# A change to a kernel

A Trainium2 kernel in raw Bass. Each change is traced through the code before it is run; then its result is given, and at the end why.

## The inputs

The reference program's inputs, by name, type and shape:

~~~text
L0_attn_a_hidden_states: float32 [1, 1024, 512]
L0_attn_a_w_qkv: float32 [768, 512]
L0_attn_a_b_qkv: float32 [768]
L0_attn_a_w_dense: float32 [512, 512]
L0_attn_a_b_dense: float32 [512]
L0_attn_b_Wqkv: float32 [512, 384]
L0_attn_b_bqkv: float32 [384]
L0_attn_b_Wo: float32 [128, 512]
L0_attn_b_bo: float32 [512]
L0_ffn_W_up: float32 [512, 512]
L0_ffn_gate_w: float32 [4, 512]
L0_ffn_expert_bias: float32 [4]
L0_ffn_lora_A: float32 [4, 8, 512]
L0_ffn_lora_B: float32 [4, 512, 8]
L1_attn_a_Wq: float32 [512, 4096]
L1_attn_a_bq: float32 [4096]
L1_attn_a_Wk: float32 [512, 1024]
L1_attn_a_bk: float32 [1024]
L1_attn_a_Wv: float32 [512, 1024]
L1_attn_a_bv: float32 [1024]
L1_attn_a_Wo: float32 [4096, 512]
L1_attn_a_bo: float32 [512]
L1_attn_b_w_qkv: float32 [768, 512]
L1_attn_b_b_qkv: float32 [768]
L1_attn_b_w_dense: float32 [512, 512]
L1_attn_b_b_dense: float32 [512]
L1_ffn_gate_w: float32 [16, 512]
L1_ffn_bias: float32 [16]
L1_ffn_Wg: float32 [16, 256, 512]
L1_ffn_Wu: float32 [16, 256, 512]
L1_ffn_Wd: float32 [16, 512, 256]
L1_ffn_Sg: float32 [256, 512]
L1_ffn_Su: float32 [256, 512]
L1_ffn_Sd: float32 [512, 256]
~~~

## The kernel

This version passes the check below. Parts that the changes do not touch are left out, as marked.

~~~python
from collections import Counter
from contextlib import ExitStack, contextmanager
import concourse.bass as bass
from concourse import mybir
ALU = mybir.AluOpType
ACT = mybir.ActivationFunctionType
F32 = mybir.dt.float32
F32R = mybir.dt.float32r
BF16 = mybir.dt.bfloat16
U32 = mybir.dt.uint32
AX_X = mybir.AxisListType.X
P = 128
T = 1024
# ... lines 14 to 16 left out
HALF = T // 2
BLK = HALF // P
# ... lines 19 to 21 left out
NH, NKV, HD = 32, 8, 16
GH = NH // NKV
# ... lines 24 to 26 left out
D = 128
SCALE = float(D) ** -0.5
NE0, RANK = 4, 8
ZR = NE0 * RANK
NE, INNER, TOPK = 16, 256, 4
# ... lines 32 to 39 left out
def stage(nc, name):
    sems = []
    with ExitStack() as scope:
        def sb(n, shape, dt=F32, at=scope):
            return at.enter_context(nc.sbuf_tensor(f"{name}_{n}", shape, dt))
        def sem(n):
            sems.append(nc.alloc_semaphore(f"{name}_{n}"))
            return sems[-1]
# ... lines 48 to 50 left out
class Shared:
    def __init__(self, nc, ctx):
        def sb(name, shape, dt=F32):
            return ctx.enter_context(nc.sbuf_tensor(name, shape, dt))
        self.x = sb("x", [P, NT, H])
        self.ident, self.ident_b = sb("ident", [P, P]), sb("ident_b", [P, P], BF16)
        self.ones = sb("ones", [P, H])
        self.mask_b = sb("mask_b", [P, P], BF16)
        self.stats = sb("stats", [P, NT, 6])
# ... lines 60 to 62 left out
        self.pair = [ctx.enter_context(nc.psum_tensor(f"pair{i}", [P, 2 * HALF], F32)) for i in range(2)]
# ... lines 64 to 66 left out
class SmallExperts:
    def __init__(self, nc, scope):
        def sb(name, shape):
            return scope.enter_context(nc.sbuf_tensor(f"lora_{name}", shape, F32))
        self.w, self.ga = sb("w", [P, KC, H]), sb("ga", [P, KC, NE0 + ZR])
        self.bm, self.ebias = sb("bm", [P, H]), sb("ebias", [P, NE0])
        self.loaded, self.b_loaded = nc.alloc_semaphore("lora_loaded"), nc.alloc_semaphore("lora_b_loaded")
        self.filled = nc.alloc_semaphore("lora_filled")
class OneHead:
    def __init__(self, nc, scope, d):
        def sb(name, shape):
            return scope.enter_context(nc.sbuf_tensor(f"one_{name}", shape, F32))
# ... lines 79 to 81 left out
        self.w_loaded, self.loaded = nc.alloc_semaphore("one_w_loaded"), nc.alloc_semaphore("one_loaded")
    def load(self, sp):
        sp.dma_start(self.w[:, :, :], self.d["L0b_w"]).then_inc(self.w_loaded, 16)
        sp.dma_start(self.bq[:, :], self.d["L0b_bqk"]).then_inc(self.loaded, 16)
        sp.dma_start(self.bv[:, :], self.d["L0b_bv"].partition_broadcast(P)).then_inc(self.loaded, 16)
        sp.dma_start(self.wo[:, :], self.d["L0b_wo"]).then_inc(self.loaded, 16)
        sp.dma_start(self.bo[:, :], self.d["L0b_bo"].partition_broadcast(P)).then_inc(self.loaded, 16)
class Normalisation:
    def __init__(self, sb, sem, depth=2):
# ... lines 91 to 96 left out
def ln_stats(dve, g, n, moments_known=False):
    moments = 0 if moments_known else NT
    if not moments_known:
        for t in range(NT):
            dve.bn_stats(g.stats[:, t, :], g.x[:, t, :]).then_inc(n.step, 1)
    for t in range(NT):
        if not moments_known:
            dve.wait_ge(n.step, NT)
        dve.bn_aggr(n.mv[:, t, :], g.stats[:, t, :]).then_inc(n.step, 1)
    dve.wait_ge(n.step, moments + NT)
    dve.tensor_scalar_add(n.veps[:, :], n.mv[:, :, 1], EPS).then_inc(n.step, 1)
    dve.wait_ge(n.std_ready, 1)
    dve.reciprocal(n.rstd[:, :], n.std[:, :]).then_inc(n.step, 1)
    dve.wait_ge(n.step, moments + NT + 2)
def ln_root(act, n, moments_known=False):
    act.wait_ge(n.step, (0 if moments_known else NT) + NT + 1)
    act.activation(n.std[:, :], n.veps[:, :], ACT.Sqrt).then_inc(n.std_ready, 1)
def ln_row(dve, g, n, t):
    if t >= n.depth:
        dve.wait_ge(n.turned, t - n.depth + 1)
    dve.tensor_scalar(n.xn[:, t % n.depth, :], g.x[:, t, :], n.mv[:, t, 0:1], n.rstd[:, t:t + 1],
                      ALU.subtract, ALU.mult).then_inc(n.row_ready, 1)
# ... lines 119 to 121 left out
        mm = pe.transpose(g.bank(4 + t % 2)[:, k * P:(k + 1) * P], n.xn[:, t % n.depth, k * P:(k + 1) * P], g.ident[:, :])
# ... lines 123 to 125 left out
def output_bias(pool, g, n, bd, loaded, count, biased):
    pool.wait_ge(loaded, count)
    for t in range(NT):
        pool.wait_ge(n.row_ready, t + 1)
        pool.tensor_tensor(g.x[:, t, :], g.x[:, t, :], bd[:, :], ALU.add).then_inc(biased, 1)
def constants(nc, g, d):
    with stage(nc, "const") as (sb, sem):
        done = sem("done")
        loaded = sem("loaded")
        with nc.Block() as block:
            @block.sync
            def _(sp):
                sp.dma_start(g.x[:, :, :], d["x"]).then_inc(loaded, 16)
                sp.wait_ge(loaded, 16)
            @block.gpsimd
            def _(pool):
                pool.memset(g.ident[:, :], 0.0).then_inc(done, 1)
                pool.memset(g.mask_b[:, :], 0.0).then_inc(done, 1)
                pool.memset(g.ones[:, :], 1.0).then_inc(done, 1)
                pool.wait_ge(done, 3)
                pool.affine_select(out=g.ident[:, :], in_=g.ident[:, :], compare_op=ALU.not_equal, fill=1.0,
                                   base=0, pattern=[[-1, P]], channel_multiplier=1).then_inc(done, 1)
                pool.affine_select(out=g.mask_b[:, :], in_=g.mask_b[:, :], compare_op=ALU.is_ge, fill=BIG,
                                   base=0, pattern=[[-1, P]], channel_multiplier=1).then_inc(done, 1)
                pool.wait_ge(done, 5)
                pool.tensor_copy(g.ident_b[:, :], g.ident[:, :]).then_inc(done, 1)
# ... lines 152 to 162 left out
FILLS, GROUPS = fills(), groups()
NF, NG = len(FILLS), len(GROUPS)
NF0 = sum(f[0] < BLK for f in FILLS)
NU = NG * GH
GROUPS_BEFORE = (0, sum(c == 0 for c, _ in GROUPS), NG)
def first_query(c, kt):
    return max(0, kt - BLK * c) * P
# ... lines 170 to 203 left out
FIRST_FILLS = [("F", 0, n) if token == "f" else ("R", 0, 0) for token, n in opening16("PE") if token in "fr"]
def projected(rest):
# ... lines 206 to 211 left out
        if n >= 1 and first:
            out.append(first.pop(0))
    out += first[:2] + [("T", NKV - 1, 1)] + first[2:4]
    out += [("Y", BLK), *first[4:], ("Y", BLK + 1)]
# ... lines 216 to 221 stand in the diff
    for kv in range(NKV):
        count = Counter()
        for token in " ".join(ORDER16).split():
            n = count[token]
            count[token] += 1
            if token == "s":
                out.append(("S", kv, n))
            elif token == "f" and kv + 1 < NKV:
                out.append(("F", kv + 1, n))
            elif token == "r" and kv + 1 < NKV:
                out.append(("R", kv + 1, 0))
            elif token == "x" and kv + 1 < NKV:
# ... lines 234 to 238 left out
            elif token == "w" and (kv or n >= 2):
                out.append(("W", *divmod(weighed // 2, NG), weighed % 2))
# ... lines 241 to 247 left out
    at = out.index(("T", NKV - 1, 0)) + 1
    return out[:at] + projected(out[at:] + [("W", NKV - 1, NG - 1, 0), ("W", NKV - 1, NG - 1, 1)])
STEPS16 = steps16()
BANK16, BEFORE16 = {}, {}
def banks16():
    last = {}
    loop = [s for s in STEPS16 if s[0] in "FRTY" or s[0] == "Z" and s[2] == 0]
# ... lines 255 to 266 left out
class Heads16:
    def __init__(self, sb, sem):
        self.xT = sb("xT", [P, KC, T])
        self.w = sb("w", [P, KC, QKV])
        self.bias = sb("bias", [P, QKV])
# ... lines 272 to 274 left out
        self.bd = sb("bd", [P, H])
        self.v = sb("v", [P, NT, NKV, HD])
# ... lines 277 to 279 left out
        self.qkT = sb("qkT", [P, NQK, T], BF16)
# ... lines 281 to 290 left out
        self.probsT = sb("probsT", [P, 2, GH, 2 * HALF])
# ... lines 292 to 296 left out
        self.tables_loaded, self.out_loaded = sem("tables_loaded"), sem("out_loaded")
# ... lines 298 to 300 left out
        self.fill_ready, self.fill_read, self.least_ready = sem("fill_ready"), sem("fill_read"), sem("least_ready")
        self.parts_ready, self.seen_ready, self.probs_ready = sem("parts_ready"), sem("seen_ready"), sem("probs_ready")
        self.parts_step, self.most_turned, self.most_copied = sem("parts_step"), sem("most_turned"), sem("most_copied")
        self.slots_ready = sem("slots_ready")
        self.pv_ready, self.ctxT_ready, self.ctx_turned = sem("pv_ready"), sem("ctxT_ready"), sem("ctx_turned")
# ... lines 306 to 311 stand in the diff
        pad_row, pad_step = sb("pad_row", [P, H]), sem("pad_step")
        a = Heads16(sb, sem)
        with nc.Block() as block:
            @block.sync
            def _(sp):
                sp.dma_start(a.w[:, :, :], d[name + "_wqkv"]).then_inc(a.w_loaded, 16)
                sp.dma_start(a.bias[:, :], d[name + "_bqkv"].partition_broadcast(P)).then_inc(a.tables_loaded, 16)
                sp.dma_start(a.cos[:, :, :, :], d["cos16"]).then_inc(a.tables_loaded, 16)
                sp.dma_start(a.sin[:, :, :, :], d["sin16"]).then_inc(a.tables_loaded, 16)
                sp.dma_start(a.wd[:, :, :], d[name + "_wd"]).then_inc(a.out_loaded, 16)
                sp.dma_start(a.bd[:, :], d[name + "_bd"].partition_broadcast(P)).then_inc(a.out_loaded, 16)
                if first:
# ... lines 324 to 329 left out
                    sp.dma_start(g.lora.ga[:, :, :], d["L0f_ga"]).then_inc(g.lora.loaded, 16)
                    sp.dma_start(g.lora.w[:, :, :], d["L0f_w"]).then_inc(g.lora.loaded, 16)
                    sp.dma_start(g.lora.ebias[:, :], d["L0f_bias"].partition_broadcast(P)).then_inc(g.lora.loaded, 16)
# ... lines 333 to 336 left out
            def _(pool):
# ... lines 338 to 351 left out
                def split_most(kv, c):
                    tiles = slice(c * BLK, (c + 1) * BLK)
                    first = 5 * (2 * kv + c)
                    ones = g.ones[:, 0:BLK * GH].rearrange("p (t j) -> p t j", t=BLK)
                    pool.wait_ge(a.least_ready, kv * 2 + c + 1)
                    if kv:
                        pool.wait_ge(a.most_turned, 2 * (kv - 1) + c + 1)
                    pool.tensor_tensor(a.most[:, :, :], a.zero[:, :].rearrange("p (t j) -> p t j", t=BLK),
                                       a.least[:, 0, tiles, :], ALU.subtract).then_inc(a.parts_step, 1)
                    pool.wait_ge(a.parts_step, first + 1)
                    pool.tensor_tensor(a.parts[:, tiles, :, 0], a.most[:, :, :], ones, ALU.mult).then_inc(a.parts_step, 1)
                    pool.wait_ge(a.parts_step, first + 2)
                    pool.tensor_tensor(a.most_rest[:, :, :], a.most[:, :, :], a.parts[:, tiles, :, 0], ALU.subtract)\
                        .then_inc(a.parts_step, 1)
                    pool.wait_ge(a.parts_step, first + 3)
                    pool.tensor_tensor(a.parts[:, tiles, :, 1], a.most_rest[:, :, :], ones, ALU.mult)\
                        .then_inc(a.parts_step, 1)
                    pool.wait_ge(a.parts_step, first + 4)
                    pool.tensor_tensor(a.parts[:, tiles, :, 2], a.most_rest[:, :, :], a.parts[:, tiles, :, 1], ALU.subtract)\
                        .then_inc(a.parts_step, 1)
                    pool.wait_ge(a.parts_step, first + 5)
                    pool.sem_inc(a.parts_ready, 1)
                if first:
                    pool.memset(pad_row[:, :], 0.0).then_inc(pad_step, 1)
                    pool.memset(g.lora.bm[:, :], 0.0).then_inc(g.lora.filled, 1)
                for token, n in opening16("POOL"):
                    if token == "p":
                        second_rest(n)
# ... lines 380 to 389 stand in the diff
                    act.wait_ge(ln.turned, t + 1)
                    act.activation(a.xT[:, :, t * P:(t + 1) * P], turned_row(g, t), ACT.Copy).then_inc(a.xT_ready, 1)
                def row_evac(kv, c, j):
                    act.wait_ge(a.most_turned, 2 * kv + c + 1)
                    act.activation(a.qkT[KS:P, kv * GH + j, c * HALF:(c + 1) * HALF],
                                   g.bank(BANK16["R", kv, c])[32 * j:32 * j + 32, :], ACT.Copy).then_inc(a.most_copied, 1)
                def exponentials(kv, n):
                    i, j = divmod(n, GH)
                    c, kt = GROUPS[i]
                    w = sum(HALF - first_query(c, k) for k in (kt, kt + 1))
                    act.wait_ge(a.seen_ready, kv * NU + n + 1)
                    if kv * NG + i >= 2:
                        act.wait_ge(a.pv_ready, 2 * (kv * NG + i - 1))
                    act.activation(a.probsT[:, i % 2, j, 0:w], g.pair[n % 2][:, 0:w], ACT.Exp, scale=-1.0)\
                        .then_inc(a.probs_ready, 1)
# ... lines 405 to 410 left out
                def context_copy(kv, c):
                    act.wait_ge(a.pv_ready, 2 * (kv * NG + GROUPS_BEFORE[c + 1]))
# ... lines 413 to 415 left out
                ln_root(act, ln, not first)
                def first_parts(t):
# ... lines 418 to 422 left out
                    act.activation(stack[:, NH:NQK, 1:6:2, :],
                                   rc[:, NH:NQK, :].unsqueeze(2).to_broadcast([P, NKV, 3, HD]), ACT.Copy)\
                        .then_inc(a.split1, 1)
                def stack_copy(m):
                    t, n = divmod(m, 5)
                    act.wait_ge(a.stackT_ready, m + 1)
                    act.activation(a.qkT[:, 8 * n:8 * n + 8, t * P:(t + 1) * P],
# ... lines 430 to 450 left out
            def _(pe):
# ... lines 452 to 464 left out
                def turn_stack(m):
# ... lines 466 to 472 left out
                    for i in range(8):
                        mm = pe.transpose(g.bank(6 + m % 2).bitcast(BF16)[:, i * P:(i + 1) * P],
                                          a.stacks[:, t % 2, 8 * n + i, :, :].rearrange("p s d -> p (s d)"),
                                          g.ident_b[:, :])
# ... lines 477 to 481 left out
                def bank_free(step):
                    before = BEFORE16.get(step)
                    if before and before[0] == "F":
                        pe.wait_ge(a.fill_read, before[1] * NF + before[2] + 1)
# ... lines 486 to 491 left out
                    elif before:
                        pe.wait_ge(a.added, before[1] + 1)
                def fill(kv, f):
                    qt, part, first, heads, w = FILLS[f]
                    bank_free(("F", kv, f))
                    to = g.bank(BANK16["F", kv, f])
                    for i in range(heads):
                        o, k = i * w, part * HALF
                        masked = part == banks_of(qt) - 1
                        mm = pe.matmul(to[:, o:o + w], a.qkT[0:KS, kv * GH + first + i, qt * P:(qt + 1) * P],
                                       a.qkT[0:KS, kv + NH, k:k + w], start=True, stop=not masked)
                        if masked:
                            mm = pe.matmul(to[:, o + w - P:o + w], g.ident_b[:, :], g.mask_b[:, :],
                                           start=False, stop=True)
                    mm.then_inc(a.fill_ready, 1)
                def seen(kv, n):
                    i, j = divmod(n, GH)
                    c, pair = GROUPS[i]
                    u = kv * NU + n
                    if u >= 2:
                        pe.wait_ge(a.probs_ready, u - 1)
                    pe.wait_ge(a.most_copied, row_number(kv, c, j) + 1)
                    o = 0
# ... lines 515 to 525 stand in the diff
                    pe.wait_ge(a.parts_ready, 2 * kv + c + 1)
                    bank_free(("R", kv, c))
                    to = g.bank(BANK16["R", kv, c])
                    for i in range(BLK):
                        mm = pe.matmul(to[:, i * P:(i + 1) * P], a.parts[:, c * BLK + i, :, :].rearrange("p j s -> p (j s)"),
                                       g.ident_b[:, :], start=True, stop=True)
# ... lines 532 to 538 stand in the diff
                        pe.wait_ge(a.ctxT_ready, 2 * kv + c)
                    kt = pair + half
                    q = first_query(c, kt)
                    o = half * (HALF - first_query(c, pair))
                    for j in range(GH):
                        mm = pe.matmul(g.bank(6)[32 * j:32 * j + 32, q:HALF], a.vg[:, kv % 2, kt, :],
                                       a.probsT[:, i % 2, j, o:o + HALF - q], start=kt == 0,
                                       stop=kt == BLK * (c + 1) - 1)
# ... lines 547 to 554 left out
                def turn_o(t):
                    pe.wait_ge(a.ctx_ready, 2 * (NKV - 1) + t // BLK + 1)
# ... lines 557 to 561 left out
                def project(t, k):
                    if k == 0:
                        pe.wait_ge(a.out_loaded, 32)
# ... lines 565 to 601 left out
            def _(dve):
                ln_stats(dve, g, ln, not first)
                def add_query_bias(t):
# ... lines 605 to 608 left out
                    dve.tensor_tensor(a.qks[:, t % 2, 0:NH, :].rearrange("p h d -> p (h d)"), g.bank(2 * (t % 2)),
                                      a.bias[:, 0:H], ALU.add).then_inc(a.qkv_read, 1)
                def add_other_bias(t):
                    b = 2 * (t % 2) + 1
                    dve.wait_ge(a.qkv_ready, 2 * t + 2)
                    dve.tensor_tensor(a.qks[:, t % 2, NH:NQK, :].rearrange("p h d -> p (h d)"), g.bank(b)[:, 0:P],
                                      a.bias[:, H:H + P], ALU.add).then_inc(a.rope_step, 1)
                    dve.tensor_tensor(a.v[:, t, :, :].rearrange("p h d -> p (h d)"), g.bank(b)[:, P:2 * P],
                                      a.bias[:, H + P:QKV], ALU.add).then_inc(a.qkv_read, 1)
# ... lines 618 to 639 left out
                def second_parts(t):
# ... lines 641 to 644 left out
                    dve.tensor_copy(stack[:, NH:NQK, 2:5:2, :],
                                    rest1[:, NH:NQK, :].unsqueeze(2).to_broadcast([P, NKV, 2, HD])).then_inc(a.rest2_ready, 1)
# ... lines 647 to 653 left out
                def lowest(kv, f):
# ... lines 655 to 657 left out
                    dve.wait_ge(a.fill_ready, kv * NF + f + 1)
# ... lines 659 to 661 left out
                    if f == NF0 - 1:
                        dve.wait_ge(a.fill_read, kv * NF + f + 1)
                        dve.sem_inc(a.least_ready, 1)
                    if f == NF - 1:
                        dve.wait_ge(a.fill_read, kv * NF + f + 1)
# ... lines 667 to 680 left out
                def add(t):
                    dve.wait_ge(a.out_ready, t + 1)
                    dve.wait_ge(a.biased, t + 1)
                    dve.tensor_tensor(g.x[:, t, :], g.bank(BANK16["Z", t, 0]), g.x[:, t, :], ALU.add).then_inc(a.added, 1)
                    dve.wait_ge(a.added, t + 1)
                    dve.bn_stats(g.stats[:, t, :], g.x[:, t, :])
                def values(kv):
                    if kv >= 2:
                        dve.wait_ge(a.pv_ready, 2 * (kv - 1) * NG)
                    dve.tensor_scalar(a.vg[:, kv % 2, :, 0:HD].unsqueeze(2), a.v[:, :, kv:kv + 1, :], 1.0, None,
                                      ALU.mult).then_inc(a.vg_ready, 1)
# ... lines 692 to 718 left out
def lora_ffn(nc, g, d, name, next_loads=None):
    with stage(nc, name) as (sb, sem):
        ln = Normalisation(sb, sem)
# ... lines 722 to 725 left out
        loaded, b_loaded = g.lora.loaded, g.lora.b_loaded
# ... lines 727 to 736 left out
        z_turned, zT_ready, out_ready, added = sem("z_turned"), sem("zT_ready"), sem("out_ready"), sem("added")
        with nc.Block() as block:
# ... lines 739 to 743 left out
            def _(pool):
# ... lines 745 to 749 left out
                for t in range(NT):
                    tile = slice(t * P, (t + 1) * P)
                    pool.wait_ge(xT_ready, t + 1)
                    pool.tensor_tensor(xh[:, :, tile], xT[:, :, tile], ones, ALU.mult).then_inc(x_high, 1)
# ... lines 754 to 757 left out
            def _(act):
                ln_root(act, ln, True)
                act.wait_ge(loaded, 48)
# ... lines 761 to 771 left out
            def _(pe):
                ln_turn(pe, g, ln, 0)
                pe.wait_ge(loaded, 48)
                for t in range(NT + 2):
                    if t + 1 < NT:
                        ln_turn(pe, g, ln, t + 1)
                    if t < NT:
# ... lines 779 to 785 left out
                        if t >= 3:
                            pe.wait_ge(added, t - 2)
# ... lines 788 to 803 left out
            def _(dve):
# ... lines 805 to 810 left out
                dve.wait_ge(loaded, 48)
                for t in range(NT + 2):
# ... lines 813 to 830 left out
                    if t >= 2:
                        dve.wait_ge(out_ready, t - 1)
                        dve.tensor_tensor(g.x[:, t - 2, :], g.bank((t - 2) % 3), g.x[:, t - 2, :], ALU.add)\
                            .then_inc(added, 1)
                        dve.wait_ge(added, t - 1)
                        dve.bn_stats(g.stats[:, t - 2, :], g.x[:, t - 2, :])
def single_head(nc, g, d, name):
    with stage(nc, name) as (sb, sem):
        ln = Normalisation(sb, sem)
        xT = sb("xT", [P, KC, T])
        w, wo, bq, bv, bo = g.one.w, g.one.wo, g.one.bq, g.one.bv, g.one.bo
        w_loaded, loaded = g.one.w_loaded, g.one.loaded
# ... lines 843 to 847 left out
        probs, probsT = sb("probs", [P, 2, T]), sb("probsT", [P, 2, NT, P])
        least, rsum, rinv = sb("least", [P, NT]), sb("rsum", [P, NT]), sb("rinv", [P, NT])
        ctxT = sb("ctxT", [P, 2, P])
        xT_ready, bias_ready, biased = sem("xT_ready"), sem("bias_ready"), sem("biased")
# ... lines 852 to 854 left out
        scores_ready, least_ready, probs_ready = sem("scores_ready"), sem("least_ready"), sem("probs_ready")
        turned, evac_dve, evac_act = sem("probs_turned"), sem("evac_dve"), sem("evac_act")
        pv_ready, ctxT_ready = sem("pv_ready"), sem("ctxT_ready")
        out_ready, rinv_ready, added = sem("out_ready"), sem("rinv_ready"), sem("added")
        with nc.Block() as block:
            @block.gpsimd
            def _(pool):
                for n in range(4):
# ... lines 863 to 865 left out
                    pool.tensor_tensor(high[:, s], tile[:, s], g.ones[:, :], ALU.mult).then_inc(qk_high, 1)
# ... lines 867 to 870 left out
            def _(act):
# ... lines 872 to 876 left out
                for h in range(2):
# ... lines 878 to 882 left out
                    act.activation(kT[:, s], g.bank(2 * h + 1), ACT.Identity, bias=bq[:, 1:2]).then_inc(qk_copied, 1)
# ... lines 884 to 888 left out
                def exps(qt):
# ... lines 890 to 892 left out
                    act.activation(probs[:, qt % 2, :], g.pair[qt % 2][:, :], ACT.Exp, bias=least[:, qt:qt + 1],
                                   scale=-1.0, accum_out=rsum[:, qt:qt + 1]).then_inc(probs_ready, 1)
# ... lines 895 to 907 left out
            def _(pe):
# ... lines 909 to 954 left out
                for qt in range(NT):
# ... lines 956 to 958 left out
                    for b in range(2):
                        if qt >= 1:
                            pe.wait_ge((evac_dve, evac_act)[b], qt)
                        for i in range(BLK):
                            kt = BLK * b + i
# ... lines 964 to 974 left out
            def _(dve):
# ... lines 976 to 979 left out
                dve.tensor_scalar(bqs[:, :], bq[:, 0:1], -SCALE, None, ALU.mult).then_inc(bias_ready, 1)
# ... lines 981 to 983 left out
                def low(qt):
                    dve.wait_ge(scores_ready, qt + 1)
                    dve.tensor_reduce(least[:, qt:qt + 1], g.pair[qt % 2][:, :], AX_X, ALU.min).then_inc(least_ready, 1)
                def add(qt):
                    dve.wait_ge(probs_ready, qt + 1)
# ... lines 989 to 991 left out
                    dve.wait_ge(biased, qt + 1)
                    dve.scalar_tensor_tensor(out=g.x[:, qt, :], in0=g.bank(7), scalar=rinv[:, qt:qt + 1],
                                             in1=g.x[:, qt, :], op0=ALU.mult, op1=ALU.add).then_inc(added, 1)
                    dve.wait_ge(added, qt + 1)
# ... lines 996 to 1024 left out
HEADS128 = NKV * GH
# ... lines 1026 to 1089 left out
PE_STEPS, ACT_STEPS, DVE_STEPS, POOL_STEPS = (steps(e) for e in ("PE", "ACT", "DVE", "POOL"))
# ... lines 1091 to 1098 left out
V_SPLIT, ADDED = ordinal(DVE_STEPS, "v"), ordinal(DVE_STEPS, "o")
# ... lines 1100 to 1128 left out
def attention128(nc, g, d, name):
    with stage(nc, name) as (sb, sem):
        ln = Normalisation(sb, sem)
# ... lines 1132 to 1135 left out
        bias = sb("bias", [P, 2 + GH, NKV])
# ... lines 1137 to 1148 left out
        loaded, biased, scaled = sem("loaded"), sem("biased"), sem("scaled")
# ... lines 1150 to 1156 left out
        scores_ready, least_ready, probs_ready = sem("scores_ready"), sem("least_ready"), sem("probs_ready")
        turned, p_high, p_split = sem("probs_turned"), sem("p_high"), sem("p_split")
        c_high, c_split, rinv_ready, added = sem("c_high"), sem("c_split"), sem("rinv_ready"), sem("added")
# ... lines 1160 to 1172 left out
        with nc.Block() as block:
            @block.sync
            def _(sp):
                sp.dma_start(bias[:, :, :], d["L1a_bias"]).then_inc(loaded, 16)
                for n, piece in enumerate(PIECE_ORDER):
# ... lines 1178 to 1180 left out
                    if n == 1:
                        sp.dma_start(cos[:, :], d["cos128"]).then_inc(loaded, 16)
                        sp.dma_start(sin[:, :], d["sin128"]).then_inc(loaded, 16)
                        sp.dma_start(bo[:, :], d["L1a_bo"].partition_broadcast(P)).then_inc(loaded, 16)
            @block.gpsimd
            def _(pool):
                for s in POOL_STEPS:
                    if s[0] == "w":
# ... lines 1189 to 1193 left out
                        pool.tensor_tensor(wh[:, slot, :], raw[:, n % RAW_SLOTS, :], g.ones[:, :], ALU.mult).then_inc(w_high, 1)
# ... lines 1195 to 1197 left out
                    elif s[0] == "x":
                        if s[1] == 0:
                            pool.wait_ge(loaded, 64)
                        pool.wait_ge(ln.row_ready, s[1] + 1)
                        pool.tensor_tensor(g.x[:, s[1], :], g.x[:, s[1], :], bo[:, :], ALU.add).then_inc(biased, 1)
                    elif s[0] in ("Qa", "Ka"):
                        kind, of, half = s[0][0], s[1], s[2]
                        r = rope_slot(kind, of, half)
                        pool.wait_ge(lin_ready, LIN[kind, of, half])
                        pool.tensor_tensor(swapped[:, r, :], swapped[:, r, :], sin[:, half * HALF:(half + 1) * HALF], ALU.mult)\
                            .then_inc(by_sin_ready, 1)
                    else:
                        kind, of, half = s[0][0], s[1], s[2]
# ... lines 1211 to 1215 left out
            def _(act):
                ln_root(act, ln, True)
                turned_rows_high(act, g, ln, xh, x_high)
                act.wait_ge(loaded, 64)
                act.wait_ge(scaled, 1)
                for s in ACT_STEPS:
                    if s[0] == "e":
# ... lines 1223 to 1228 left out
                        act.activation(probs[:, u % 2, 0:n], g.pair[u % 2][:, 0:n], ACT.Exp, bias=least[:, u % 4:u % 4 + 1],
                                       scale=-1.0, accum_out=rsum[:, h % 2, qt:qt + 1]).then_inc(probs_ready, 1)
# ... lines 1231 to 1244 left out
                    elif s[0] == "v":
                        _, kv, half = s
# ... lines 1247 to 1251 left out
                    elif s[0] == "V":
                        _, kv, half = s
                        act.wait_ge(aux_ready, AUX[s])
                        if V_MOVED[s] >= 2:
                            act.wait_ge(aux_ready, AUX["v", kv - (half == 0), 1 - half])
                        act.activation(vT[:, :], aux_bank(s), ACT.Identity, bias=bias[:, 1, kv:kv + 1]).then_inc(v_moved, 1)
                    else:
                        kind, of, half = s
# ... lines 1260 to 1267 left out
                        for o in (0, P // 2):
                            q = P // 2 - o
                            mm = act.activation(swapped[o:o + P // 2, r, :], aux_bank(s)[q:q + P // 2, :], ACT.Identity,
                                                bias=bias[q:q + P // 2, own, kv:kv + 1], scale=f)
                        mm.then_inc(lin_ready, 1)
            @block.tensor
            def _(pe):
                def bank_free(s):
# ... lines 1276 to 1279 left out
                    if held[0] == "O":
                        pe.wait_ge(added, ADDED["o", held[1], held[2]])
# ... lines 1282 to 1289 left out
                for s in PE_STEPS:
# ... lines 1291 to 1296 left out
                    elif s[0] == "s":
# ... lines 1298 to 1302 left out
                        if u >= 2:
                            pe.wait_ge(probs_ready, u - 1)
# ... lines 1305 to 1311 left out
                    elif s[0] == "t":
                        u = s[1]
                        pe.wait_ge(probs_ready, u + 1)
                        for i in range(banks_of(u % NT)):
# ... lines 1316 to 1318 left out
                            for k in range(min(BLK, u % NT + 1 - BLK * i)):
                                kt = BLK * i + k
                                mm = pe.transpose(g.bank(4 + b % 2)[:, k * P:(k + 1) * P],
                                                  probs[:, u % 2, kt * P:(kt + 1) * P], g.ident[:, :])
                            mm.then_inc(turned, 1)
                    elif s[0] == "W":
# ... lines 1325 to 1327 left out
                        for kt in range(BLK * (c + 1)):
                            o = max(0, kt - BLK * c) * P
                            mm = product(pe, aux_bank(s)[:, o:HALF], vh[:, kt, :], vl[:, kt, :], ph[c][:, kt, o:HALF],
                                         pl[c][:, kt, o:HALF], kt == 0, kt == BLK * (c + 1) - 1)
# ... lines 1332 to 1344 left out
                    else:
                        slot, half = weight_slot(piece_of(s)), slice(s[2] * HALF, (s[2] + 1) * HALF)
                        pe.wait_ge(w_split, SPLIT_NO[piece_of(s)])
                        pe.wait_ge(x_split, (s[2] + 1) * BLK)
                        for k in range(KC):
                            c = slice(k * P, (k + 1) * P)
                            mm = product(pe, aux_bank(s), wh[:, slot, c], wl[:, slot, c], xh[:, k, half], xl[:, k, half],
                                         k == 0, k == KC - 1)
                        mm.then_inc(aux_ready, 1)
            @block.vector
            def _(dve):
                ln_stats(dve, g, ln, True)
                ln_row(dve, g, ln, 0)
                ln_row(dve, g, ln, 1)
                dve.wait_ge(loaded, 64)
                dve.tensor_scalar(bias[:, 2:2 + GH, :], bias[:, 2:2 + GH, :], -SCALE, None, ALU.mult).then_inc(scaled, 1)
                for t in range(NT):
                    if t + 2 < NT:
                        ln_row(dve, g, ln, t + 2)
                    turned_rows_low(dve, g, t, xh, xl, x_high, x_split)
                for s in DVE_STEPS:
                    if s[0] == "m":
                        u = s[1]
                        dve.wait_ge(scores_ready, u + 1)
                        dve.tensor_reduce(least[:, u % 4:u % 4 + 1], g.pair[u % 2][:, 0:(u % NT + 1) * P], AX_X, ALU.min)\
                            .then_inc(least_ready, 1)
                    elif s[0] == "p":
# ... lines 1372 to 1376 left out
                    elif s[0] == "c":
                        _, h, c = s
                        tiles = slice(c * BLK, (c + 1) * BLK)
                        dve.wait_ge(probs_ready, h * NT + BLK * (c + 1))
# ... lines 1381 to 1384 left out
                    elif s[0] == "o":
                        _, h, t = s
                        if h == 0:
                            dve.wait_ge(biased, t + 1)
                        dve.wait_ge(rinv_ready, C_SPLIT["c", h, t // BLK])
                        dve.wait_ge(aux_ready, AUX["O", h, t])
                        dve.scalar_tensor_tensor(out=g.x[:, t, :], in0=aux_bank(("O", h, t)), scalar=rinv[:, h % 2, t:t + 1],
                                                 in1=g.x[:, t, :], op0=ALU.mult, op1=ALU.add).then_inc(added, 1)
                    elif s[0] == "v":
                        tiles = slice(s[2] * BLK, (s[2] + 1) * BLK)
                        dve.wait_ge(v_high, V_HIGH[s])
                        dve.tensor_tensor(vl[:, tiles, :], aux_bank(s).rearrange("p (k e) -> p k e", k=BLK),
                                          vh[:, tiles, :].bitcast(F32), ALU.subtract).then_inc(v_split, 1)
                    elif s[0] in ("Qa", "Ka"):
                        kind, of, half = s[0][0], s[1], s[2]
                        r = rope_slot(kind, of, half)
                        dve.wait_ge(lin_ready, LIN[kind, of, half])
                        dve.tensor_tensor(lin[:, r, :], lin[:, r, :], cos[:, half * HALF:(half + 1) * HALF], ALU.mult)\
                            .then_inc(by_cos_ready, 1)
                    else:
                        kind, of, half = s[0][0], s[1], s[2]
                        r = rope_slot(kind, of, half)
                        dve.wait_ge(by_cos_ready, BY_COS[kind + "a", of, half])
                        dve.wait_ge(by_sin_ready, BY_SIN[kind + "a", of, half])
# ... lines 1409 to 1412 left out
                        dve.tensor_copy(rope_to(kind, of, half, kh, qh), lin[:, r, :]).then_inc(rot_high, 1)
# ... lines 1414 to 1421 left out
def routed_ffn(nc, g, d, name, sums_dram, out=None):
    with stage(nc, name) as (sb, sem), ExitStack() as before_blocks:
        def early(n, shape, dt=F32):
            return sb(n, shape, dt, before_blocks)
        ln = Normalisation(sb, sem, NT)
# ... lines 1427 to 1470 left out
        loaded, gw_high, gw_split = sem("loaded"), sem("gw_high"), sem("gw_split")
# ... lines 1472 to 1483 left out
        out_ready, added, kept = sem("out_ready"), sem("added"), sem("kept")
# ... lines 1485 to 1492 left out
        def pair(p):
            return slice(2 * p, 2 * p + 2)
        with nc.Block() as block:
            @block.sync
            def _(sp):
                sp.dma_start(gw[:, :, :], d["L1f_gate"]).then_inc(loaded, 16)
                sp.dma_start(gb[:, :], d["L1f_bias"].partition_broadcast(P)).then_inc(loaded, 16)
# ... lines 1500 to 1519 left out
                for t in range(NT):
                    sp.wait_ge(added, t + 1)
# ... lines 1522 to 1543 left out
            def _(pool):
# ... lines 1545 to 1559 left out
                pool.iota(facts[:, :, 1].rearrange("p (t k) -> p t k", k=TOPK), [[1, NT], [0, TOPK]], base=0,
                          channel_multiplier=0, allow_small_or_imprecise_dtypes=True).then_inc(constants, 1)
                pool.wait_ge(filled, 3)
                pool.affine_select(out=before_b[:, :], in_=before_b[:, :], compare_op=ALU.is_gt, fill=0.0,
                                   base=0, pattern=[[1, P]], channel_multiplier=-1).then_inc(constants, 1)
                pool.affine_select(out=earlier[:, :, :], in_=earlier[:, :, :], compare_op=ALU.is_gt, fill=0.0,
                                   base=0, pattern=[[1, NE], [-1, NE]], channel_multiplier=0).then_inc(constants, 1)
# ... lines 1567 to 1590 left out
            def _(act):
                def weights_high(b, p, e):
# ... lines 1593 to 1600 left out
                        act.wait_ge(w_done, n - 4)
                    src = shared_raw[:, pair(p), :] if b < 0 else store[:, bass.ds(e, 1), pair(p), :].squeeze(1)
                    act.activation(wh[:, pair_set(b, p), :, :], src, ACT.Copy).then_inc(w_high, 1)
                def expert_of(b):
                    return act.value_load(block_i[0:1, b:b + 1], min_val=b // NT, max_val=NE - 1)
                def block_high(b):
                    act.wait_ge(b_turned, b + 1)
                    act.activation(bh[:, b % 2, :, :], turned_row(g, b), ACT.Copy).then_inc(b_high, 1)
                ln_root(act, ln, out is not None)
                turned_rows_high(act, g, ln, xh, x_high)
                weights_high(-1, 0, None)
                weights_high(-1, 1, None)
                for h in range(2):
                    act.wait_ge(logits_ready, h + 1)
                    act.activation(sigT[:, h * HALF:(h + 1) * HALF], g.bank(6 + h)[0:NE, :], ACT.Sigmoid)\
                        .then_inc(score_ready, 1)
                for m in range(ITEMS):
# ... lines 1618 to 1620 left out
                    act.activation(gate[:, m % 2, :], g.pair[m % 2][:, 0:HALF], ACT.Silu).then_inc(gate_ready, 1)
# ... lines 1622 to 1642 left out
            def _(pe):
# ... lines 1644 to 1687 left out
                def shared_down(t):
# ... lines 1689 to 1693 left out
                    if t >= 3:
                        pe.wait_ge(added, t - 2)
# ... lines 1696 to 1713 left out
                def turn_block(b):
# ... lines 1715 to 1717 left out
                    else:
                        pe.wait_ge(added, NT)
# ... lines 1720 to 1757 left out
                for b in range(NB + 1):
# ... lines 1759 to 1761 left out
                        turn_block(b + 2)
                    if b >= 1:
                        down(b - 1)
                    if b < NB:
                        turn_z(b)
            @block.vector
            def _(dve):
                ln_stats(dve, g, ln, out is not None)
                ln_row(dve, g, ln, 0)
                ln_row(dve, g, ln, 1)
                dve.wait_ge(loaded, 32)
                dve.tensor_copy(gwh[:, :, :], gw[:, :, :]).then_inc(gw_high, 1)
                dve.wait_ge(gw_high, 1)
                dve.tensor_tensor(gwl[:, :, :], gw[:, :, :], gwh[:, :, :].bitcast(F32), ALU.subtract).then_inc(gw_split, 1)
                for t in range(NT):
# ... lines 1777 to 1779 left out
                def weights_low(b, p, e):
                    s = pair_set(b, p)
                    dve.wait_ge(w_high, 2 * b + 3 + p)
                    src = shared_raw[:, pair(p), :] if b < 0 else store[:, bass.ds(e, 1), pair(p), :].squeeze(1)
# ... lines 1784 to 1790 left out
                def item(m):
                    c, h = m % IC, m // IC
                    dve.wait_ge(gate_ready, m + 1)
                    dve.tensor_tensor(z_all[:, c, h * HALF:(h + 1) * HALF], gate[:, m % 2, :],
                                      g.pair[m % 2][:, HALF:2 * HALF], ALU.mult).then_inc(z_ready, 1)
                def add_shared(t):
                    dve.wait_ge(out_ready, t + 1)
                    dve.tensor_tensor(g.x[:, t, :], g.bank(4 + t % 3), g.x[:, t, :], ALU.add).then_inc(added, 1)
# ... lines 1799 to 1867 left out
                for t in range(NT):
# ... lines 1869 to 1871 left out
                    dve.tensor_tensor(fact[:, picks, :, :], at_block[:, picks, :].unsqueeze(2).to_broadcast(shape),
                                      facts[:, picks, :].unsqueeze(3).to_broadcast(shape), ALU.mult).then_inc(fact_ready, 1)
# ... lines 1874 to 2015 left out
~~~

## The check

Each version is built for the chip and then run in the instruction-level simulator with its race detector on. The run must end, and the outputs must be finite and agree with the reference within bounds. A version can fail by a data race, a semaphore race, a deadlock, NaN or inf, wrong values, a read of memory that it has not written, or a refusal by the build. The simulator fills memory that was never written with NaN and refuses most reads of bytes that still belong to an earlier tile.

## Change 1, to the kernel above

~~~diff
--- before.py
+++ after.py
@@ -216,6 +216,10 @@
     for t in range(BLK, NT):
         out += tile(t) + [("Y", t + 2)] * (t + 2 < NT)
     return out
+def on_diagonal(i):
+    c, kt = GROUPS[i]
+    return kt >= BLK * c
+DIAGONAL = [i for i in range(NG) if on_diagonal(i)]
 def steps16():
     out = []
     weighed = 0
@@ -306,6 +310,7 @@
         self.rsum_ready, self.ctx_ready, self.ctxT2_ready = sem("rsum_ready"), sem("ctx_ready"), sem("ctxT2_ready")
         self.oT_ready, self.out_ready, self.biased = sem("oT_ready"), sem("out_ready"), sem("biased")
         self.added = sem("added")
+        self.selected = sem("selected")
 def attention16(nc, g, d, name, first):
     with stage(nc, name) as (sb, sem):
         ln = Normalisation(sb, sem)
@@ -380,10 +385,22 @@
                     elif token == "s":
                         split_most(0, 0)
                 output_bias(pool, g, ln, a.bd, a.out_loaded, 32, a.biased)
-                for kv in range(NKV):
-                    for c in range(2):
-                        if kv or c:
-                            split_most(kv, c)
+                def select(kv, i):
+                    c, pair = GROUPS[i]
+                    pool.wait_ge(a.probs_ready, kv * NU + (i + 1) * GH)
+                    for half in range(2):
+                        o = half * (HALF - first_query(c, pair))
+                        tile = a.probsT[:, i % 2, :, o:o + P]
+                        pool.affine_select(out=tile, in_=tile, compare_op=ALU.is_ge, fill=0.0, base=0,
+                                           pattern=[[0, GH], [1, P]], channel_multiplier=-1).then_inc(a.selected, 1)
+                split_most(0, 1)
+                for s in STEPS16:
+                    if s[0] == "S" and s[2] % GH == GH - 1 and on_diagonal(s[2] // GH):
+                        select(s[1], s[2] // GH)
+                    elif s[0] == "F" and s[2] == NF0 - 1:
+                        split_most(s[1], 0)
+                    elif s[0] == "F" and s[2] == NF - 1:
+                        split_most(s[1], 1)
             @block.scalar
             def _(act):
                 def row_copy(t):
@@ -515,11 +532,8 @@
                     for kt in (pair, pair + 1):
                         q = first_query(c, kt)
                         out = g.pair[n % 2][:, o:o + HALF - q]
-                        diagonal = kt >= BLK * c
                         mm = pe.matmul(out, a.qkT[:, kv + NH, kt * P:(kt + 1) * P],
-                                       a.qkT[:, kv * GH + j, c * HALF + q:(c + 1) * HALF], start=True, stop=not diagonal)
-                        if diagonal:
-                            mm = pe.matmul(out[:, 0:P], g.mask_b[:, :], g.ident_b[:, :], start=False, stop=True)
+                                       a.qkT[:, kv * GH + j, c * HALF + q:(c + 1) * HALF], start=True, stop=True)
                         o += HALF - q
                     mm.then_inc(a.seen_ready, 1)
                 def row(kv, c):
@@ -532,7 +546,10 @@
                     mm.then_inc(a.most_turned, 1)
                 def weigh(kv, i, half):
                     c, pair = GROUPS[i]
-                    pe.wait_ge(a.probs_ready, kv * NU + (i + 1) * GH)
+                    if on_diagonal(i):
+                        pe.wait_ge(a.selected, 2 * (kv * len(DIAGONAL) + DIAGONAL.index(i)) + half + 1)
+                    else:
+                        pe.wait_ge(a.probs_ready, kv * NU + (i + 1) * GH)
                     if i == 0 and not half:
                         pe.wait_ge(a.vg_ready, kv + 3)
                     if i in GROUPS_BEFORE and not half and 2 * kv + c:
~~~

### Trace

1. The hunks in order.
 - Module level: adds `on_diagonal(i)` and `DIAGONAL`, computed from `GROUPS`.
 - `Heads16`: adds semaphore `a.selected`.
 - Pool in `attention16`: adds `select(kv, i)`, which edits `a.probsT[:, i % 2, :, o:o + P]` in place. The `split_most` loop becomes `split_most(0, 1)` plus a walk over `STEPS16`.
 - PE `seen`: drops the `mask_b` x `ident_b` matmul into `g.pair`.
 - PE `weigh`: diagonal groups wait on `a.selected`, the others on `a.probs_ready` as before.

2. Which groups are diagonal? NT is 8 and BLK is 4. `exponentials` sums widths over `(kt, kt + 1)`, so groups are pairs of key tiles. With even pair starts, c=0 has 0 and 2, and c=1 has 0, 2, 4, 6. That gives six groups, NU=24. The old test was per tile, `kt >= BLK * c`; the new one is per pair. BLK*c is 0 or 4, so a pair starting on an even tile never straddles it. Four groups per head are diagonal: (0,0), (0,2), (1,4), (1,6). The body of `groups()` is left out, but the weigh offset arithmetic agrees with this layout.

3. Are the selected columns the old masked ones? The old code added to `out[:, 0:P]` at offset o.
 - (0,0): kt=0 at o=0, width 512; kt=1 at o=512, width 384.
 - (0,2): q=256, kt=2 at 0, width 256; kt=3 at 256, width 128.
 - (1,4) and (1,6) repeat those.
 `select` uses `o = half * (HALF - first_query(c, pair))`, giving 0/512 and 0/256. These are the same columns, and `weigh` forms o identically.

4. Is the triangle the right way round? `mask_b` keeps 0 where p - j >= 0 and holds BIG where j > p, as mask[q, k]. The old product had `mask_b` stationary, so it put mask[q, k] at partition k, column q: BIG for k > q. The new condition is -p + q >= 0 with p the key, fill 0 elsewhere, so zeros fall exactly at k > q. Pattern `[[0, GH], [1, P]]` matches tile shape [128, 4, 128], with no dependence on j. Orientation is correct.

5. What does exp now see in the triangle? It sees real scores instead of BIG. `fill` still masks before `lowest`, so the subtracted bound covers visible keys only and a future key may give exp of a positive number. Overflow needs a gap above about 88, which is unlikely for HD=16 after normalisation. Such a value is replaced by fill before `weigh`. No `accum_out` is on this activation, so no row sum takes those values there. Every triangle column was written: `start=True` matmuls cover the full width. The formation of `rsum` is left out. `vg` has room past HD, consistent with sums from the weighing matmuls, which read selected data.

6. PSUM in `seen`: dropping the second matmul needs `stop=True` on the first, and it is there. For (0,2) both outputs share one bank; the second `start=True` clears only bits, not data, and nothing accumulates into the first afterwards. `mm` is still the last matmul and carries `seen_ready`.

7. Legality: Pool works on SBUF only here. probsT is fp32 SBUF and `affine_select` in place is already used in `constants`. The GH step is within the partition row. `a.selected` reaches 2*8*4=64. `first_query`, `GROUPS` and `STEPS16` exist at module level before the function is called.

8. Write after exp: `pool.wait_ge(a.probs_ready, kv * NU + (i + 1) * GH)`. For (0, i=0) this is 4; for head 7, i=5 it is 168+24=192, the last exponential. Pool touches the slot only after all four heads of its group. Each of the two selects reads only ACT's output and writes separate columns, so the missing wait between them leaves no cross-core dependence.

9. Counts in `weigh`: head 0, first diagonal, half 0 waits 1 and half 1 waits 2; head 3, index 2 waits 2*(12+2)+1=29; the last waits 2*(28+3)+2=64. Pool issues groups in S order, ascending i within a head, two increments each. The numbers match. The removed `probs_ready` wait is carried through Pool, which waited on that value before incrementing.

10. Does PE's half 0 overlap Pool's half 1? PE reads columns 0 to HALF - q; Pool writes from HALF - q up. For (0,0) that is 0..511 against 512..639, per j. The bytes are disjoint.

11. Slot reuse: ACT waits `a.pv_ready >= 2 * (G - 1)`, so both halves of G-2 are done, and those waited for both selects. ACT's overwrite is therefore ordered after Pool's edit.

12. Order of `split_most`: `first = 5 * (2 * kv + c)` requires (0,0), (0,1), (1,0), and so on. The opening does (0,0), then the explicit (0,1). `steps16` emits only `("F", kv + 1, n)`, so STEPS16 adds heads 1 to 7, with NF0-1 before NF-1. All 16 calls occur once if each head has NF f tokens, which PE also needs.

13. Can Pool's new order deadlock? `split_most(0, 1)` precedes every select and needs `least_ready` 2, which needs all head 0 fills. Since the printed step emission makes F only for kv+1, those fills sit in the opening, before any S. Later, `split_most(kv, c)` stands at the F step that completes its fills. Its `most_turned` wait names the previous head's R, needed before the previous head's S of that block.

14. Select before weigh: `W` lags its group (`kv or n >= 2` skips the first two), so W of group G-1 comes after the last S of group G-1. Select stands at the last S of its group, earlier in the list. Exp of G needs W of G-2. ACT and DVE dispatch loops are left out; if they follow the same list, likely no cycle forms.

15. Could a Pool select delay something unsafely? The guard for DVE overwriting `least` is in left-out lines. Pool's `parts_step` and `parts_ready` increments stay attached to the same work in the same sequence, so any wait on them still means the same thing.

16. Weighing: geometry, orientation, counts and slot reuse all close. The riskiest access is Pool's in-place write to probsT against ACT and PE, closed by the `probs_ready` wait, the `selected` waits and ACT's `pv_ready` wait. What remains open is a cycle through unseen ACT or DVE order, or a very large unmasked exponential. A pass is expected.

Verdict before the run: it passes the check (chance of passing: 83 in 100).

### Result

The version produced NaN or inf.

~~~text
NonfiniteError: dt.float32@pair0_set:[[1024, 128], [1, 896]]_acted has 2 nonfinite elements, 0.001743861607142857%
~~~

## Trying a fix

Step 5 named this overflow, then dismissed it. `pair0`, 128 by 896, is an even head's `Exp` on a 512 + 384 diagonal group; 2 of 114688 elements is the printed percentage. `select` comes too late. `Relu` before `Exp` caps future keys; unmasking `fill` instead could underflow visible keys.

~~~diff
--- before.py
+++ after.py
@@ -311,5 +311,5 @@
         self.oT_ready, self.out_ready, self.biased = sem("oT_ready"), sem("out_ready"), sem("biased")
         self.added = sem("added")
-        self.selected = sem("selected")
+        self.selected, self.clipped = sem("selected"), sem("clipped")
 def attention16(nc, g, d, name, first):
     with stage(nc, name) as (sb, sem):
@@ -416,4 +416,7 @@
                     w = sum(HALF - first_query(c, k) for k in (kt, kt + 1))
                     act.wait_ge(a.seen_ready, kv * NU + n + 1)
+                    if on_diagonal(i):
+                        act.activation(g.pair[n % 2][:, 0:w], g.pair[n % 2][:, 0:w], ACT.Relu).then_inc(a.clipped, 1)
+                        act.wait_ge(a.clipped, GH * (kv * len(DIAGONAL) + DIAGONAL.index(i)) + j + 1)
                     if kv * NG + i >= 2:
                         act.wait_ge(a.pv_ready, 2 * (kv * NG + i - 1))
~~~

After `Relu` no diagonal exponent exceeds zero, so `Exp` is at most 1 and `select` clears the triangle. Visible keys should already be nonnegative up to rounding, as `least` is likely their minimum. `clipped` orders the PSUM rewrite before `Exp` and ends at 128; PE still waits on `probs_ready`. Risks are one more semaphore, ACT calling units out of order, and a deadlock or race later in the run that the overflow hid. Chance of passing: 80 in 100.

The patched version passed the check.

The run confirms that capping the exponent cures the nonfinite result, with `select` kept; the patched version was not run on a chip. The price is an in-place ACT pass and a wait before each diagonal `Exp`, over the whole width, so small negative values of visible keys are clipped too. The pass shows this harmless for the inputs that were run; beyond them it rests on the left-out body of `lowest`, which the forecast guesses. No other printed place shows the slip.

## Why change 1 failed

A subtracted extreme bounds an exponential only for the keys it was taken over. `fill` still adds `g.mask_b` under `if masked:`, so a future key can lie outside that bound, and where its value x in `g.pair` is below about -88.7, fp32 exp(-x) overflows. Before the change, the `g.mask_b` × `g.ident_b` matmul in `seen` put BIG there ahead of `Exp`, giving exp(-BIG) = 0.

On a chip, `affine_select` would write 0.0 over those elements before `weigh` reads them. How it treats an inf input was not run, so harm is unclear.

The trace in hindsight. Step 5 went wrong. It had the mechanism, "a future key may give exp of a positive number", then closed it with "unlikely for HD=16 after normalisation". No printed line bounds the scores: normalisation bounds the rows in `n.xn`, while the loaded `_wqkv` and `_bqkv` set the size of queries and keys.

Its second closure, "replaced by fill before `weigh`", answers only whether the inf reaches the sum. The stated check also lists NaN or inf as a failure by itself, and the message shows that the activation's output is inspected.

Step 16 repeated the risk as an aside and still forecast a pass. The deciding recounts in steps 3, 4, 9 and 12 hold, and the patched version passed with the selects and the order of `split_most` unchanged. None of these bears on the overflow.

To carry over. When a mask moves from before an exponential to after it, check whether the subtracted extreme covers the masked keys too. If it does not, look for a bound or a cap on how far their scores can pass that extreme, because a later select does not stop the exponential itself from overflowing.
